# A change to a kernel

A Trainium2 kernel in raw Bass. Each change is traced through the code before it is run; then its result is given, and at the end why.

## The inputs

From the reference program:

~~~python
kernel_name = 'mk_gnn_preln_d2_gnn_r32_03bb27'
~~~

The reference program's inputs, by name, type and shape:

~~~text
x: float32 [3125, 256]
src: int32 [50000]
dst: int32 [50000]
edge_weight: float32 [50000]
L0_gnn_W: float32 [256, 256]
L0_gnn_b: float32 [256]
L1_gnn_Wq: float32 [256, 256]
L1_gnn_bq: float32 [256]
L1_gnn_Wk: float32 [256, 256]
L1_gnn_bk: float32 [256]
L1_gnn_Wv: float32 [256, 256]
L1_gnn_bv: float32 [256]
L1_gnn_Wskip: float32 [256, 256]
L1_gnn_bskip: float32 [256]
L1_gnn_Wo: float32 [256, 256]
L1_gnn_bo: float32 [256]
L1_gnn_W1: float32 [256, 1024]
L1_gnn_b1: float32 [1024]
L1_gnn_W2: float32 [1024, 256]
L1_gnn_b2: float32 [256]
L1_gnn_g1: float32 [256]
L1_gnn_be1: float32 [256]
L1_gnn_g2: float32 [256]
L1_gnn_be2: float32 [256]
~~~

## The kernel

This version passes the check below. Parts that the changes do not touch are left out, as marked.

~~~python
import concourse.bass as bass
from concourse import mybir
from concourse.alu_op_type import AluOpType as ALU
from contextlib import ExitStack
def gnn_two_layers(nc, a, out):
    f32, bf16, i32 = mybir.dt.float32, mybir.dt.bfloat16, mybir.dt.int32
    ACT = mybir.ActivationFunctionType
    AX = mybir.AxisListType
    P = 128
    N, D = a["x"].shape
    E = a["src"].shape[0]
    NT = -(-N // P)
# ... lines 13 to 15 left out
    T = -(-(-(-E // P) + NT) // (2 * CT)) * 2 * CT
    C = T // CT
# ... lines 18 to 20 left out
    TP = T // TG
# ... lines 22 to 24 left out
    FK = F // P
    DK = D // P
    AW = D + H
# ... lines 28 to 38 left out
    brk_rep = scratch("brk_rep", (T, H, 2 * P), f32)
    run_lin = scratch("run_lin", (2, T), f32)
    key_lin = scratch("key_lin", (T * P + P,), f32)
    brk_lin = scratch("brk_lin", (T * P + P,), f32)
    loc_lin = scratch("loc_lin", (T * P,), bf16)
    nt_lin = scratch("nt_lin", (T,), i32)
    sup_tab = scratch("sup_tab", (NT * P, D), f32)
    kv_tab = scratch("kv_tab", (NT * P, 2 * D), f32)
    x2_tab = scratch("x2_tab", (NT * P, D), f32)
    ctx = ExitStack()
    with ctx:
# ... lines 50 to 53 left out
        BIGR = sb("big_region", [P, 2 * CT * 2 * D])
        Xs = BIGR[:, 0:NT * D].rearrange("p (n d) -> p n d", d=D)
# ... lines 56 to 73 left out
        row = {}
        for k in ("bs", "bo", "b2", "g1", "be1", "g2", "be2"):
            row[k] = BIGR[:, o:o + D]
# ... lines 77 to 101 left out
        Hn, HT, SO = prep([2, D]), prep([2, D]), prep([2, 2 * D])
# ... lines 103 to 105 left out
        AB = prep([4, P])
# ... lines 107 to 117 left out
        ACC = sb("node_sums", [P, NT, AW])
        QHM = sb("queries", [P, NT, 2 * D], bf16)
        R = sb("edge_rows", [P, G4, 4, AW])
        A = sb("edge_to_node", [P, 2, 4, P])
        OT = sb("node_to_edge", [P, 2, 4, P], bf16)
# ... lines 123 to 126 left out
        src_e = sb("src_e", [P, T], i32)
        loc_e = sb("loc_e", [P, T])
        w_e = sb("w_e", [P, T])
        SRC = sb("chunk_src", [P, 2, CT], i32)
        LOC = sb("chunk_loc", [P, 2, CT])
# ... lines 132 to 135 left out
        run_f = sb("run_f", [H, T])
        run_b = sb("run_b", [H, T])
        run_br = sb("run_br", [H, T])
# ... lines 139 to 144 left out
        nt_row = sb("nt_row", [1, T], i32)
# ... lines 146 to 152 left out
        epsc = sb("epsc", [P, 1])
# ... lines 154 to 164 left out
        ST = sb("ln_stats", [P, NT, 6])
        MV = sb("ln_mv", [P, NT, 2])
        RS = sb("ln_rs", [P, NT])
        SD = sb("ln_sd", [P, NT])
        NM = sb("ln_nm", [P, NT])
        row["b0"], row["bq"] = sb("row_b0", [P, D]), sb("row_bq", [P, D])
        row_kv = sb("row_kv", [P, 2 * D])
        b1c = sb("b1c", [P, FK])
        c_d = sb("c_d", [H, 4])
# ... lines 174 to 179 stand in the diff
                eng.wait_ge(s, v)
        spare = {}
        def ge_alone(eng, s, v):
            if isinstance(v, int):
                ge(eng, s, v)
# ... lines 185 to 188 left out
            eng.wait_ge(S["consts"], 11)
            eng.wait_ge(s, spare[eng.engine])
        def held(eng, v):
            return v if isinstance(v, int) else eng.snap(v)
        def each_node_tile(eng, step):
            step(0, 0, 0)
            step(1, 1, 0)
            step(2, 0, 1)
            step(3, 1, 1)
            with eng.Fori(2, NT // 2) as i:
                step(2 * i, 0, i)
                step(2 * i + 1, 1, i)
            step(NT - 1, 0, NT // 2)
        def each_chunk(eng, step):
            step(0, 0)
            step(0, 1)
            with eng.Fori(1, C // 2) as i:
                step(i, 0)
                step(i, 1)
        def rows_done(eng, c, k):
            ge_alone(eng, S["r_ready" if k < 2 else "r_ready_2"], 2 * c + k % 2 + 1)
        def each_l1_step(eng, step):
            step(0, 0, True, 0)
            step(0, 1, True, 1)
            step(1, 0, True, 2)
            with eng.Fori(1, C // 2 - 1) as i:
                step(i, 1, True, 3)
                step(i + 1, 0, True, 3)
            step(C // 2 - 1, 1, True, 3)
            step(C // 2, 0, False, 3)
        def before(i, par):
            return (i, 0) if par else (i - 1, 1)
        def each_step(eng, parts):
            least, most = min(l for l, _ in parts), max(l for l, _ in parts)
            first, last = 3, NT - 1 - most
            last -= (last - first + 1) % 2
            def fixed(n):
                for lead, part in parts:
                    m = n + lead
                    if 0 <= m < NT:
                        part(m, m % 2, m // 2)
            for n in range(-most, first):
                fixed(n)
            with eng.Fori(first // 2, (last + 1) // 2) as i:
                for u in range(2):
                    for lead, part in parts:
                        k = first % 2 + u + lead
                        part(2 * i + k, k % 2, i + k // 2)
            for n in range(last + 1, NT - least):
                fixed(n)
        def node(t, n):
            return t[:, bass.ds(n, 1), :].rearrange("p a d -> p (a d)")
        def dma_load(eng, dst, src, s):
            eng.dma_start(dst, src).then_inc(s, 16)
        def flat(t):
            return t.rearrange("a b -> (a b)")
        def w_view(w):
# ... lines 246 to 254 stand in the diff
            max_moved last_f carry_f max_f carry_b max_b
            df_ready ex_ready c_diff c_exp c_sel_r cs_ready acc_scaled
            ob_ready ab_ready a1_ready r_ready r_ready_2 rden_ready ag_done ag_added cs_done
            fin_w den_ready f_h f_hb f_att f_pt f_hT f_skip f_sa f_sapt f_saT f_wo f_y f_st f_sd f_t
            f_z f_zb f_zpt f_zT f_ff1 f_relu f_ff2 f_y2 f_st2 f_sd2 f_t2 f_xb f_out
            """.split()
        S = {n: sem(n) for n in names}
# ... lines 262 to 287 left out
        @block.sync
        def _(sp):
            load = lambda dst, src, s: dma_load(sp, dst, src, s)
            load(dst_i[0:125, :], a["dst"].rearrange("(p n) -> p n", p=125), S["dst_in"])
            sp.wait_ge(S["zeroed"], 1)
# ... lines 293 to 302 stand in the diff
            with nc.allow_non_contiguous_dma(reason="one column per 128 biases, 4 KiB in all"):
                load(b1c[:, :], a["L1_gnn_b1"].rearrange("(m p) -> p m", p=P), S["fin_w"])
            def store_support(n, par, i):
                first = held(sp, n * P)
                sp.wait_ge(S["ln_so"], n + 1)
                sp.dma_start(sup_tab[bass.ds(first, P), :], SO[:, par, 0:D]).then_inc(so_stored[par], 16)
            each_node_tile(sp, store_support)
# ... lines 310 to 312 left out
            sp.dma_start(brk_lin[T * P:T * P + 1].rearrange("(a n) -> a n", a=1), edge_c[:, 1:2]
# ... lines 314 to 322 left out
            for v in range(2):
                for k in range(TG):
                    with nc.allow_non_contiguous_dma(reason="one number per edge tile"):
                        sp.dma_start(run_lin[v, k * TP:(k + 1) * TP].rearrange("(p n) -> p n", n=1),
                                       run2[0:TP, v, k:k + 1]).then_inc(S["breaks"], 16)
# ... lines 328 to 335 stand in the diff
                sp.dma_start(kv_tab[bass.ds(first, P), :], SO[:, par, :]).then_inc(kv_stored[par], 16)
            each_node_tile(sp, store_kv)
            sp.wait_ge(S["breaks"], REP_STORED)
            sp.wait_ge(kv_stored[0], 16 * (NT // 2 + 1))
            sp.wait_ge(kv_stored[1], 16 * (NT // 2))
            def load_chunk(i, par):
# ... lines 342 to 345 left out
                sp.dma_start(LB[:, par, :], loc_lin[bass.ds(first, CE)].partition_broadcast(P)
# ... lines 347 to 350 left out
                sp.dma_start(BRK[:, par, :], brk_rep.rearrange("t h j -> (t h) j")[bass.ds(first, P), :]
# ... lines 352 to 356 left out
            for k, n in (("bs", "bskip"), ("bo", "bo"), ("b2", "b2"), ("g1", "g1"), ("be1", "be1"),
                         ("g2", "g2"), ("be2", "be2")):
                load(row[k][:, :], a["L1_gnn_" + n].partition_broadcast(P), S["fin_w"])
            load(WS, w_view(a["L1_gnn_Wskip"]), S["fin_w"])
            load(WO, w_view(a["L1_gnn_Wo"]), S["fin_w"])
            load(W1, w_view(a["L1_gnn_W1"]), S["fin_w"])
            load(W2, w_view(a["L1_gnn_W2"]), S["fin_w"])
# ... lines 364 to 366 left out
            def load_x2(n, par, i):
                first = held(sp, n * P)
                ge(sp, S["f_h"], n - 1)
                sp.dma_start(fin["x2"][:, par, :], x2_tab[bass.ds(first, P), :]).then_inc(x2_in[par], 16)
            def load_xo(n, par, i):
                first = held(sp, n * P)
                ge(sp, S["f_out"], n - 1)
                sp.dma_start(fin["xo"][:, par, :], x2_tab[bass.ds(first, P), :]).then_inc(xo_in[par], 16)
            def store_out(n, par, i):
                first = held(sp, n * P)
                sp.wait_ge(S["f_out"], n + 1)
                if isinstance(n, int) and n == NT - 1:
                    sp.dma_start(out[NFULL * P:N, :], fin["out"][0:NREST, par, :]).then_inc(out_stored[par], 16)
                else:
                    sp.dma_start(out[bass.ds(first, P), :], fin["out"][:, par, :]).then_inc(out_stored[par], 16)
# ... lines 382 to 385 left out
        def _(pool):
            g = nc.gpsimd
            g.memset(Xs[:, NFULL, :], 0.0).then_inc(S["zeroed"], 1)
            g.memset(zpad[:, :], 0).then_inc(S["consts"], 1)
            g.memset(ident[:, :], 0.0).then_inc(S["consts"], 1)
            g.iota(iota_j[:, :], [[1, P]], base=0, channel_multiplier=0,
                   allow_small_or_imprecise_dtypes=True).then_inc(S["consts"], 1)
            g.iota(iota_p[:, :], [[0, 1]], base=0, channel_multiplier=1,
                   allow_small_or_imprecise_dtypes=True).then_inc(S["consts"], 1)
            g.iota(iota_t[:, :], [[TP, TG]], base=0, channel_multiplier=1,
                   allow_small_or_imprecise_dtypes=True).then_inc(S["consts"], 1)
            g.memset(ones[:, :], 1.0).then_inc(S["consts"], 1)
            g.memset(epsc[:, :], EPS).then_inc(S["consts"], 1)
            g.memset(edge_c[:, 0:1], -1.0).then_inc(S["consts"], 1)
            g.memset(edge_c[:, 1:2], -BIG).then_inc(S["consts"], 1)
            g.memset(below[:, :], -BIG).then_inc(S["consts"], 1)
            pool.wait_ge(S["consts"], 2)
            g.affine_select(out=ident[:, :], in_=ident[:, :], compare_op=ALU.not_equal, fill=1.0, base=0,
                            pattern=[[-1, P]], channel_multiplier=1).then_inc(S["consts"], 1)
            pool.wait_ge(S["consts"], 11)
            for dst, src, z in ((src_pad, a["src"], zpad[:, :]), (dst_pad, a["dst"], zpad[:, :]),
                                (w_pad, a["edge_weight"], zpad[:, :].bitcast(f32))):
# ... lines 408 to 414 stand in the diff
                for k in range(TG):
                    pool.indirect_dma_start(dst[0:TP, k, :], None, flat(src).rearrange("(a n) -> a n", a=1),
                                            bass.IndirectOffsetOnAxis(e0_i[0:TP, k:k + 1], 1)
                                            ).then_inc(S["rows_gathered"], 16)
            for k in range(TG):
# ... lines 420 to 435 left out
            def gather_support(i, par):
                c = 2 * i + par
                pool.wait_ge(S["staged0"], 3 * c + 1)
                for j in range(CT):
                    ge_alone(pool, S["l0_mm"], CT * (c - 1) + j + 1)
                    pool.indirect_dma_start(G0[:, j, :], None, sup_tab,
# ... lines 442 to 452 stand in the diff
                pool.wait_ge(S["ex_ready"], c + 1)
                j = par * CT + 4 * k
                g.tensor_tensor(R[:, k, :, 0:D].rearrange("p t (h d) -> p t h d", d=HD),
                                KV[:, j:j + 4, D:2 * D].rearrange("p t (h d) -> p t h d", d=HD),
                                EX[:, par, 4 * k:4 * k + 4, :].unsqueeze(3).to_broadcast([P, 4, H, HD]),
                                ALU.mult).then_inc(S["r_ready_2"], 1)
            def gather_kv(i, par):
                c = 2 * i + par
                later = not (isinstance(i, int) and i == 0)
                pool.wait_ge(S["staged_src"], c + 1)
                for j in range(CT):
                    if later and j % 4 == 0:
                        rows_done(pool, c - 2, j // 4)
                    pool.indirect_dma_start(KV[:, par * CT + j, :], None, kv_tab,
                                            bass.IndirectOffsetOnAxis(SRC[:, par, j:j + 1], 0)
                                            ).then_inc(landed[(par * CT + j) // 2], 16)
# ... lines 469 to 474 stand in the diff
            with pool.Fori(2, C // 2) as i:
                gather_kv(i, 0)
                gather_kv(i, 1)
            for par in range(2):
                for k in (2, 3):
                    rows(C // 2 - 1, par, k)
            pool.wait_ge(S["fin_w"], 12 * 16)
            pool.wait_ge(S["den_ready"], 2)
            def attention(n, par, i):
                ge(pool, S["f_sa"], n - 1)
                g.tensor_tensor(fin["att"][:, par, :].rearrange("p (h d) -> p h d", d=HD),
                                ACC[:, bass.ds(n, 1), 0:D].rearrange("p a (h d) -> p (a h) d", d=HD),
                                RD[:, bass.ds(n, 1), :].rearrange("p a h -> p (a h)").unsqueeze(2)
                                .to_broadcast([P, H, HD]), ALU.mult).then_inc(S["f_att"], 1)
                pool.wait_ge(S["f_att"], 2 * n + 1)
                g.tensor_tensor(fin["att"][:, par, :], fin["att"][:, par, :], row["bs"][:, :], ALU.add
                                ).then_inc(S["f_att"], 1)
            def rows_and_bias(n, par, i):
                pool.wait_ge(S["f_h"], n + 1)
                ge(pool, S["f_y"], n - 1)
                g.tensor_tensor(fin["hb"][:, par, :], fin["h"][:, par, :], row["bo"][:, :], ALU.add
                                ).then_inc(S["f_hb"], 1)
            def z_and_bias(n, par, i):
                pool.wait_ge(S["f_z"], n + 1)
                ge(pool, S["f_y2"], n - 1)
                g.tensor_tensor(fin["zb"][:, par, :], f1["z"][:, :], row["b2"][:, :], ALU.add
                                ).then_inc(S["f_zb"], 1)
            def x_and_bias(n, par, i):
                pool.wait_ge(xo_in[par], 16 * (i + 1))
                g.tensor_tensor(fin["xo"][:, par, :], fin["xo"][:, par, :], row["be2"][:, :], ALU.add
                                ).then_inc(S["f_xb"], 1)
            each_step(pool, [(2, attention), (-1, x_and_bias), (2, rows_and_bias), (1, z_and_bias)])
# ... lines 507 to 516 stand in the diff
                    ge(act, so_stored[par], 16 * i)
                    A_(SO[:, par, 0:D], ps[2 + par][:, 0:D], ACT.Copy).then_inc(S["ln_so"], 1)
                def split(m):
                    act.wait_ge(S["q_left"], 2 * m + 1)
                    A_(node(QHM, m)[:, 0:D], QF, ACT.Copy).then_inc(S["q_split"], 1)
                    act.wait_ge(S["q_left"], 2 * m + 2)
                    A_(node(QHM, m)[:, D:2 * D], QR, ACT.Copy).then_inc(S["q_split"], 1)
                def step(n, par, i):
                    if not (isinstance(n, int) and n == NT - 1):
                        norm(n + 1, 1 - par)
# ... lines 527 to 537 stand in the diff
                    evac(NT - 1, 0, NT // 2)
# ... lines 539 to 552 stand in the diff
                    act.wait_ge(lb_in[par], 16 * (i + 1))
                ge(act, S["ot_ready"], G)
                A_(OB.rearrange("p t e -> p (t e)"), LB[:, par, 4 * P * k:4 * P * (k + 1)], ACT.Abs,
                   bias=minus_p[:, :]).then_inc(S["ob_ready"], 1)
                act.wait_ge(S["ob_ready"], G + 1)
                ge(act, S["qe_done"], 2 * (G - 1))
                A_(OT[:, k % 2], OB[:, :, :], ACT.Relu, bias=1.0, scale=-1.0).then_inc(S["ot_ready"], 1)
            def edge_to_node(i, par, k):
# ... lines 561 to 564 left out
                for t in range(4):
                    last = A_(AB[:, t, :], iota_j[:, :], ACT.Abs, bias=LOC[:, par, 4 * k + t:4 * k + t + 1])
                last.then_inc(S["ab_ready"], 1)
                act.wait_ge(S["ab_ready"], G + 1)
                ge(act, S["ag_done"], 4 * (G - 1))
                A_(A[:, k % 2], AB[:, :, :], ACT.Relu, bias=1.0, scale=-1.0).then_inc(S["a1_ready"], 1)
            def denominators(i, par, k):
# ... lines 572 to 575 left out
                A_(R[:, k, :, D:AW], EX[:, par, 4 * k:4 * k + 4, :], ACT.Copy).then_inc(S["rden_ready"], 1)
            def l1_step(i, par, has_c, p):
                c = 2 * i + par
                pi, pp = before(i, par)
# ... lines 580 to 588 left out
                if p >= 1:
                    A_(LOC[:, pp, :], loc_e[:, bass.ds((c - 1) * CT, CT)], ACT.Copy, scale=-1.0
                       ).then_inc(S["staged_loc"], 1)
                    edge_to_node(pi, pp, 0)
                    if p >= 2:
                        act.wait_ge(S["c_diff"], 2 * (c - 1))
                        ge(act, S["cs_ready"], c - 2)
                        A_(c_s[:, pp:pp + 1], c_d[:, 2:3], ACT.Exp, scale=SCALE).then_inc(S["c_exp"], 1)
# ... lines 597 to 599 left out
                    A_(EX[:, pp], DF[:, :, :], ACT.Exp, scale=SCALE).then_inc(S["ex_ready"], 1)
# ... lines 601 to 603 left out
                if has_c and not (isinstance(i, int) and c == C - 1):
# ... lines 605 to 612 left out
            def rows_of(n, par, i):
# ... lines 614 to 616 left out
                A_(fin["h"][:, par, :], fin["x2"][:, par, :], ACT.Relu, bias=NM[:, bass.ds(n, 1)],
                   scale=RS[:, bass.ds(n, 1)]).then_inc(S["f_h"], 1)
            def rows_across(n, par, i):
                act.wait_ge(S["f_pt"], n + 1)
                ge(act, S["f_skip"], n)
                A_(f1["hT"][:, :], ps[0][:, 0:D], ACT.Copy).then_inc(S["f_hT"], 1)
            def attention_across(n, par, i):
                act.wait_ge(S["f_sapt"], n + 1)
                ge(act, S["f_wo"], n)
                A_(f1["saT"][:, :], ps[2][:, 0:D], ACT.Copy).then_inc(S["f_saT"], 1)
            def deviation(n, par, i):
                act.wait_ge(S["f_st"], 2 * (n + 1))
                ge(act, S["f_t"], 2 * n)
                A_(fsd[:, 0:1], fmv[:, 0, 1:2], ACT.Sqrt, bias=epsc[:, :]).then_inc(S["f_sd"], 1)
            def z_across(n, par, i):
                act.wait_ge(S["f_zpt"], n + 1)
                ge(act, S["f_ff1"], 2 * (n - 1))
                A_(fin["zT"][:, par, :], ps[4][:, 0:D], ACT.Copy).then_inc(S["f_zT"], 1)
            def relus(part):
                def half(n, par, i):
                    act.wait_ge(S["f_ff1"], 2 * n + part + 1)
                    ge(act, S["f_ff2"], n)
                    for m in range(4 * part, 4 * part + 4):
                        last = A_(F1[:, m, :], ps[5 + part][:, m % 4 * P:(m % 4 + 1) * P], ACT.Relu,
                                  bias=b1c[:, m:m + 1])
                    last.then_inc(S["f_relu"], 1)
                return half
            def deviation2(n, par, i):
                act.wait_ge(S["f_st2"], 2 * (n + 1))
                ge(act, S["f_t2"], 2 * n)
                A_(fsd[:, 1:2], fmv[:, 1, 1:2], ACT.Sqrt, bias=epsc[:, :]).then_inc(S["f_sd2"], 1)
# ... lines 648 to 651 left out
        @block.vector
        def _(dve):
            V = nc.vector
            chained = [0]
            def link(ins):
# ... lines 657 to 675 stand in the diff
                link(V.tensor_scalar(junk[0:125, :], dst_i[0:125, :], float(P * (b + 1)), None, ALU.is_lt,
                                     ALU.add, accum_out=cnt_p[0:125, b:b + 1]))
            V.tensor_scalar(minus_p[:, :], iota_p[:, :], -1.0, None, ALU.mult).then_inc(S["sel_ready"], 1)
            V.memset(TB[:, 0:1], 0.0)
            V.memset(OFF[:, 0:1], 0.0)
# ... lines 681 to 684 left out
            V.tensor_copy(sel_hT[:, :, :], ident[0:H, 0:H].unsqueeze(1).to_broadcast([H, CT, H])
                          ).then_inc(S["sel_ready"], 1)
            dve.wait_ge(S["total"], 1)
            link(V.tensor_copy(OFF[:, 1:NT + 1], ps[4][:, 0:NT]))
            link(V.tensor_tensor(nb[:, :], OFF[:, 1:NT + 1], OFF[:, 0:NT], ALU.subtract))
            link(V.tensor_scalar(nti[:, :], nb[:, :], 1.0 / P, (P - 1.0) / P - 0.5 + 1.0 / 512, ALU.mult, ALU.add))
            link(V.tensor_copy(ntf[:, :], nti[:, :]))
            link(V.tensor_tensor_scan(TB[:, 1:NT + 1], ones[:, 0:NT], ntf[:, :], 0.0, ALU.mult, ALU.add))
            link(V.scalar_tensor_tensor(Dd[:, :], TB[:, 0:NT], -float(P), OFF[:, 0:NT], ALU.mult, ALU.add))
            link(V.tensor_tensor(dD[:, 0:NT - 1], Dd[:, 1:NT], Dd[:, 0:NT - 1], ALU.subtract))
            B = [P, TG, NT - 1]
            def over_tiles(v):
                return v.unsqueeze(1).to_broadcast(B)
            link(V.tensor_tensor(ge_, iota_t[:, :].unsqueeze(2).to_broadcast(B), over_tiles(TB[:, 1:NT]), ALU.is_ge))
            link(V.tensor_tensor(ge2, ge_, over_tiles(dD[:, 0:NT - 1]), ALU.mult))
            link(V.tensor_tensor(ge3, ge_, over_tiles(nb[:, 1:NT]), ALU.mult))
# ... lines 701 to 703 left out
            link(V.scalar_tensor_tensor(s4["E0"][:, :], iota_t[:, :], float(P), s4["DD"][:, :], ALU.mult, ALU.add))
            link(V.scalar_tensor_tensor(s4["LEN"][:, :], s4["EE"][:, :], OFF[:, 1:2], s4["E0"][:, :],
                                        ALU.add, ALU.subtract))
            link(V.tensor_scalar(bk_i[:, :], s4["BK"][:, :], 1.0, None, ALU.mult))
            link(V.tensor_scalar(s4["B1"][:, :], s4["BK"][:, :], float(P), 1.0, ALU.mult, ALU.add))
# ... lines 709 to 715 stand in the diff
                                 over_edges(s4["LEN"]), ALU.is_lt))
            dve.wait_ge(S["rows_gathered"], 3 * TG * 16)
            V.scalar_tensor_tensor(key1[0:TP], dst_r[0:TP], 1.0, live[0:TP], ALU.add, ALU.mult
                                   ).then_inc(S["keys_ready"], 1)
            dve.wait_ge(S["keys_ready"], 1)
            link(V.tensor_tensor(loc_m[0:TP], key1[0:TP], over_edges(s4["B1"]), ALU.subtract))
            V.tensor_copy(loc_b[0:TP], loc_m[0:TP]).then_inc(S["keys_ready"], 1)
            V.tensor_copy(src_f[0:TP], src_r[0:TP]).then_inc(S["tr_in"], 1)
            dve.wait_ge(S["tr_out"], 1)
            V.tensor_copy(loc_e[:, :], ps[5][:, 0:T])
# ... lines 726 to 732 stand in the diff
                dve.load(regs, nt_row[0:1, bass.ds(first, 4)])
                return [dve.snap(r, min_val=0, max_val=NT - 1) for r in regs]
            def stage0(i, par):
                c = 2 * i + par
                cols = bass.ds(c * CT, CT)
# ... lines 738 to 740 left out
            def weights(i, par, k):
                c = 2 * i + par
                ge(dve, S["l0_mm"], CT * c + 4 * (k - 1))
                for t in range(4):
                    j = 4 * k + t
                    last = V.tensor_scalar(A[:, k % 2, t, :], iota_j[:, :], LOC[:, par, j:j + 1],
                                           WGT[:, par, j:j + 1], ALU.is_equal, ALU.mult)
                last.then_inc(S["onehot0"], 1)
            def sums0(i, par):
                c = 2 * i + par
                dve.wait_ge(S["staged0"], 3 * c + 3)
                if not (isinstance(i, int) and i == C // 2 - 1 and par):
                    stage0(i + par, 1 - par)
                weights(i, par, 0)
                for k in range(G4):
# ... lines 756 to 758 left out
                    for t in range(4):
                        n = c * CT + 4 * k + t
                        dve.wait_ge(S["l0_mm"], n + 1)
                        ge(dve, S["l0_added"], n)
                        s_ = ACC[:, bass.ds(nt[t], 1), 0:D].rearrange("p a d -> p (a d)")
                        V.tensor_tensor(s_, ps[t][:, 0:D], s_, ALU.add).then_inc(S["l0_added"], 1)
# ... lines 765 to 768 left out
            V.tensor_scalar(brk[0:TP], brk[0:TP], -BIG, None, ALU.mult).then_inc(S["brk_ready"], 1)
# ... lines 770 to 772 left out
            V.tensor_reduce(run2[0:TP, 0, :], brk[0:TP], AX.X, ALU.min)
            V.tensor_reduce(run2[0:TP, 1, :], brk_next[0:TP], AX.X, ALU.min).then_inc(S["next_ready"], 1)
            with dve.Fori(1, C // 2 - 1) as i:
                sums0(i, 0)
                sums0(i, 1)
# ... lines 778 to 790 stand in the diff
                V.tensor_tensor(QF, ps[2 + par][:, 0:D], row["bq"][:, :], ALU.add).then_inc(S["q_left"], 1)
                ge(dve, kv_stored[par], 16 * i)
                V.tensor_tensor(SO[:, par, :], ps[4 + par][:, :], row_kv[:, :], ALU.add).then_inc(S["ln_so"], 1)
                dve.wait_ge(S["q_split"], 2 * n + 1)
                V.tensor_tensor(QR, QF, node(QHM, n)[:, 0:D], ALU.subtract).then_inc(S["q_left"], 1)
                dve.wait_ge(S["q_split"], 2 * n + 2)
                V.tensor_tensor(node(QLO, n), QR, node(QHM, n)[:, D:2 * D], ALU.subtract)
            dve.wait_ge(S["breaks"], RUN_IN)
            each_node_tile(dve, biases)
            V.tensor_copy(run_br[:, :], run_b[:, ::-1]).then_inc(S["sel_ready"], 1)
            def stage_src(i, par):
                V.tensor_copy(SRC[:, par, :], src_e[:, bass.ds((2 * i + par) * CT, CT)]).then_inc(S["staged_src"], 1)
            def products(i, par, u):
# ... lines 804 to 807 left out
                V.tensor_tensor(PR[u % 2], KV[:, par * CT + 2 * u:par * CT + 2 * u + 2, 0:D],
                                ps[u % 2][:, :].rearrange("p (t d) -> p t d", d=D), ALU.mult
# ... lines 810 to 823 left out
            def forward_1(i, par, part):
                c = 2 * i + par
                if part == 0:
# ... lines 827 to 829 left out
                else:
                    dve.wait_ge(S["last_f"], 2 * c + 1)
                    V.tensor_scalar(ends[:, 0, :], sel_t[:, :], F1s[:, P - 1:P], None, ALU.mult
                                    ).then_inc(S["last_f"], 1)
            def forward_2(i, par, carried):
# ... lines 835 to 838 left out
                V.tensor_tensor_scan(cf[:, par, :], run_f[:, bass.ds(c * CT, CT)], ps[3][0:H, 128:128 + CT],
                                     first, ALU.add, ALU.max).then_inc(S["carry_f"], 1)
            def pick_start(k, at_, done, before_, part):
                if part == 0:
                    V.tensor_tensor(pick[:, k, :], ps[3][:, at_:at_ + CT], sel_t[:, :], ALU.mult).then_inc(done, 1)
# ... lines 844 to 846 left out
            def forward_3(i, par, part):
                c = 2 * i + par
                if part == 0:
                    dve.wait_ge(S["max_moved"], 6 * c + 3)
                if part < 2:
                    pick_start(0, 160, S["max_f"], 5 * c, part)
                    return
                dve.wait_ge(S["max_f"], 5 * c + part)
                if part == 2:
                    scan(F2s, BRK[:, par, 0:P], ps[2][:, 0:P], start[:, 0:1], False).then_inc(S["max_f"], 1)
                elif part == 3:
                    scan(B1s, BRK[:, par, P:2 * P], F2s, -BIG, True).then_inc(S["max_f"], 1)
                else:
                    V.tensor_scalar(ends[:, 1, :], sel_t[:, :], B1s[:, 0:1], None, ALU.mult).then_inc(S["max_f"], 1)
            def backward_2(i, par):
# ... lines 862 to 864 left out
                V.tensor_tensor_scan(cb[:, par, 0:CT][:, ::-1], run_br[:, bass.ds(T - (c + 1) * CT, CT)],
                                     ps[3][0:H, 192:192 + CT][:, ::-1], -BIG, ALU.add, ALU.max
                                     ).then_inc(S["carry_b"], 1)
            def backward_3(i, par, part):
                c = 2 * i + par
                if part == 0:
                    dve.wait_ge(S["max_moved"], 6 * c + 5)
                if part < 2:
                    pick_start(1, 224, S["max_b"], 3 * c, part)
# ... lines 874 to 876 left out
            def carry(i, par, part):
                c = 2 * i + par
                if part == 0:
# ... lines 880 to 882 left out
                else:
                    dve.wait_ge(S["c_diff"], 2 * c - 1)
                    ge(dve, S["c_exp"], c - 1)
                    V.scalar_tensor_tensor(c_d[:, 2:3], BRK[0:H, par, 0:1], 0.0, c_d[:, 0:1], ALU.is_equal, ALU.mult
                                           ).then_inc(S["c_diff"], 1)
            def carry_diag(i, par):
                c = 2 * i + par
                dve.wait_ge(S["c_exp"], c)
                V.scalar_tensor_tensor(c_diag[:, par, :], ident[0:H, 0:H], c_s[:, par:par + 1], ident[0:H, 0:H],
                                       ALU.mult, ALU.subtract).then_inc(S["cs_ready"], 1)
# ... lines 893 to 898 left out
            def rows(i, par, k):
# ... lines 900 to 903 left out
                V.tensor_tensor(R[:, k, :, 0:D].rearrange("p t (h d) -> p t h d", d=HD),
                                KV[:, j:j + 4, D:2 * D].rearrange("p t (h d) -> p t h d", d=HD),
                                EX[:, par, 4 * k:4 * k + 4, :].unsqueeze(3).to_broadcast([P, 4, H, HD]),
                                ALU.mult).then_inc(S["r_ready"], 1)
            def rescale(i, par):
# ... lines 909 to 912 left out
                s_ = ACC[:, bass.ds(nt, 1), 0:D].rearrange("p a (h d) -> p (a h) d", d=HD)
                V.scalar_tensor_tensor(s_, ps[2][:, 256:256 + H].unsqueeze(2).to_broadcast([P, H, HD]), 1.0, s_,
                                       ALU.add, ALU.mult).then_inc(S["acc_scaled"], 1)
                d_ = ACC[:, bass.ds(nt, 1), D:AW].rearrange("p a h -> p (a h)")
                V.scalar_tensor_tensor(d_, ps[2][:, 256:256 + H], 1.0, d_, ALU.add, ALU.mult).then_inc(S["acc_scaled"], 1)
            def add(i, par, k, ts):
# ... lines 919 to 923 left out
                for t in ts:
# ... lines 925 to 927 left out
                    s_ = ACC[:, bass.ds(nt_of[t], 1), :].rearrange("p a d -> p (a d)")
                    V.tensor_tensor(s_, ps[4 + t][:, 0:AW], s_, ALU.add).then_inc(S["ag_added"], 1)
            nt_of = [0] * 4
            def l1_step(i, par, has_c, p):
                pi, pp = before(i, par)
# ... lines 933 to 941 left out
                def y(f, *args):
                    if p >= 1:
                        f(pi, pp, *args)
                def z(f, *args):
                    if p >= 2:
# ... lines 947 to 952 stand in the diff
                y(forward_2, p >= 2), m(1), a(1, 0), y(forward_3, 0), l(1), y(forward_3, 1), a(1, 1)
                y(forward_3, 2), m(2), y(forward_3, 3), a(1, 2), y(forward_3, 4), l(2), a(1, 3)
                y(backward_2), m(3), a(2, 0), y(backward_3, 0), l(3), y(backward_3, 1), a(2, 1)
# ... lines 956 to 962 stand in the diff
            add(C // 2 - 1, 1, 0, [2, 3])
            for k in range(1, G4):
                add(C // 2 - 1, 1, k, range(4))
            def stats(k, src, ready, st, sd_used):
                def part(n, par, i):
                    dve.wait_ge(ready, n + 1)
                    ge(dve, sd_used, n)
                    V.bn_stats(fst[:, k, :], fin[src][:, par, :]).then_inc(st, 1)
                    ge_alone(dve, st, 2 * n + 1)
                    V.bn_aggr(fmv[:, k, :], fst[:, k, :]).then_inc(st, 1)
                return part
# ... lines 974 to 989 left out
            def norm1(n, par, i):
                dve.wait_ge(S["f_sd"], n + 1)
                V.reciprocal(frs[:, 0:1], fsd[:, 0:1]).then_inc(S["f_t"], 1)
                V.scalar_tensor_tensor(f1["t"][:, :], fin["y"][:, par, :], fmv[:, 0, 0:1], row["g1"][:, :],
                                       ALU.subtract, ALU.mult).then_inc(S["f_t"], 1)
# ... lines 995 to 997 left out
                V.scalar_tensor_tensor(f1["z"][:, :], f1["t"][:, :], frs[:, 0:1], row["be1"][:, :],
                                       ALU.mult, ALU.add).then_inc(S["f_z"], 1)
            def norm2(n, par, i):
                dve.wait_ge(S["f_sd2"], n + 1)
                V.reciprocal(frs[:, 1:2], fsd[:, 1:2]).then_inc(S["f_t2"], 1)
                V.scalar_tensor_tensor(f1["t2"][:, :], fin["y2"][:, par, :], fmv[:, 1, 0:1], row["g2"][:, :],
                                       ALU.subtract, ALU.mult).then_inc(S["f_t2"], 1)
# ... lines 1005 to 1007 left out
                V.scalar_tensor_tensor(fin["out"][:, par, :], f1["t2"][:, :], frs[:, 1:2], fin["xo"][:, par, :],
                                       ALU.mult, ALU.add).then_inc(S["f_out"], 1)
            dve.wait_ge(S["ag_added"], T)
            V.tensor_scalar(RD[:, :, :], ACC[:, :, D:AW], 1e-16, None, ALU.add).then_inc(S["den_ready"], 1)
            dve.wait_ge(S["den_ready"], 1)
            V.reciprocal(RD[:, :, :], RD[:, :, :]).then_inc(S["den_ready"], 1)
# ... lines 1014 to 1017 left out
        def _(pe):
            mm, tr = nc.tensor.matmul, nc.tensor.transpose
            pe.wait_ge(S["consts"], 11)
            pe.wait_ge(S["chain"], NT)
            mm(ps[4][:, 0:NT], ones[0:125, :], cnt_p[0:125, :], start=True, stop=True).then_inc(S["total"], 1)
            def node_products(before, products):
                def product(m, par):
                    pe.wait_ge(S["ln_ht"], before + m + 1)
                    ge(pe, S["ln_so"], before + m - 1)
                    for bank, w, width in products:
                        for k in range(DK):
                            last = mm(ps[bank + par][:, 0:width], HT[:, par, k * P:(k + 1) * P], w[:, k, :],
                                      start=(k == 0), stop=(k == DK - 1))
                    last.then_inc(S["ln_mm"], 1)
                def step(n, par, i):
                    pe.wait_ge(S["ln_h"], before + n + 1)
                    ge(pe, S["ln_ht"], before + n - 1)
                    for k in range(DK):
                        last = tr(ps[par][:, k * P:(k + 1) * P], Hn[:, par, k * P:(k + 1) * P], ident[:, :])
                    last.then_inc(S["ln_pt"], 1)
                    if not (isinstance(n, int) and n == 0):
                        product(n - 1, 1 - par)
                each_node_tile(pe, step)
                product(NT - 1, 0)
            pe.wait_ge(S["w0_in"], 16)
            node_products(0, [(2, W0, D)])
            pe.wait_ge(S["tr_in"], 1)
            for bank, t_ in ((5, loc_m), (6, src_f), (7, w_r.bitcast(f32))):
                for k in range(TG):
                    last = tr(ps[bank][:, k * TP:(k + 1) * TP], t_[0:TP, k, :], ident[0:TP, 0:TP])
            last.then_inc(S["tr_out"], 1)
            pe.wait_ge(S["ln_so"], NT)
            def sums0(i, par):
                c = 2 * i + par
                for j in range(CT):
                    n = CT * c + j
                    if j % 4 == 0:
                        pe.wait_ge(S["onehot0"], G4 * c + j // 4 + 1)
                    if j % 2 == 0:
                        pe.wait_ge(landed[j // 2], 32 * (c + 1))
                    ge(pe, S["l0_added"], n - 3)
# ... lines 1059 to 1065 stand in the diff
            regs = [pe.alloc_register(f"pe_nt{k}") for k in range(4)]
            nt_of = [0] * 4
            def queries(i, par, u):
                c = 2 * i + par
                k = u // 2
                if u % 2 == 0:
                    pe.load(regs, nt_row[0:1, bass.ds(c * CT + 4 * k, 4)])
# ... lines 1073 to 1075 left out
                for t in range(2):
                    e = 2 * (u % 2) + t
                    parts = (node(QHM, nt_of[e])[:, 0:D], node(QHM, nt_of[e])[:, D:2 * D], node(QLO, nt_of[e]))
                    for x, part in enumerate(parts):
                        last = mm(ps[u % 2][:, t * D:(t + 1) * D], OT[:, k % 2, e, :], part,
                                  start=(x == 0), stop=(x == 2))
                last.then_inc(S["qe_done"], 1)
# ... lines 1083 to 1124 left out
            def l1_step(i, par, has_c, p):
                c = 2 * i + par
                pi, pp = before(i, par)
# ... lines 1128 to 1154 left out
                has_next = has_c and not (isinstance(i, int) and c == C - 1)
# ... lines 1156 to 1169 left out
            def across(bank, t_, s_):
                for k in range(DK):
                    last = tr(ps[bank][:, k * P:(k + 1) * P], t_[:, k * P:(k + 1) * P], ident[:, :])
                last.then_inc(s_, 1)
            def times(bank, tT, w, s_):
                for k in range(DK):
                    last = mm(ps[bank][:, 0:D], tT[:, k * P:(k + 1) * P], w[:, k, :], start=(k == 0), stop=(k == DK - 1))
                last.then_inc(s_, 1)
# ... lines 1178 to 1197 left out
            def up(part):
                def half(n, par, i):
                    pe.wait_ge(S["f_zT"], n + 1)
                    ge(pe, S["f_relu"], 2 * (n - 1) + part + 1)
                    for m in range(4 * part, 4 * part + 4):
                        for k in range(DK):
                            last = mm(ps[5 + part][:, m % 4 * P:(m % 4 + 1) * P], W1[:, k, m * P:(m + 1) * P],
                                      fin["zT"][:, par, k * P:(k + 1) * P], start=(k == 0), stop=(k == DK - 1))
                    last.then_inc(S["f_ff1"], 1)
                return half
            def down(part):
                def half(n, par, i):
                    if part == 0:
                        ge(pe, S["f_y2"], n)
                    pe.wait_ge(S["f_relu"], 2 * n + part + 1)
                    for m in range(4 * part, 4 * part + 4):
                        last = mm(ps[7][:, 0:D], F1[:, m, :], W2[:, m, :], start=(m == 0), stop=(m == FK - 1))
                    if part:
                        last.then_inc(S["f_ff2"], 1)
                return half
            pe.wait_ge(S["fin_w"], 12 * 16)
            pe.wait_ge(S["ag_added"], T)
# ... lines 1220 to 1237 left out
~~~

## The check

Each version is built for the chip and then run in the instruction-level simulator with its race detector on. The run must end, and the outputs must be finite and agree with the reference within bounds. A version can fail by a data race, a semaphore race, a deadlock, NaN or inf, wrong values, a read of memory that it has not written, or a refusal by the build. The simulator fills memory that was never written with NaN and refuses most reads of bytes that still belong to an earlier tile. The race detector takes semaphore waits and drains, with what follows from them, as order. Queue order serves between TensorE's matmuls and transposes, except in the row-tile case below; on another engine it does not order a compute instruction's write after an earlier compute instruction's read, whatever the distance. It also counts as data races, when nothing orders them, two engines on one PSUM bank and 32-partition quadrant, reads included; two matmuls from different row tiles of one tiling mode into one bank and quadrant; and two Pool instructions in which different Q7 cores both read or both write the same 16 partitions, the cores being counted from each operand's start partition. A wait on an engine's compute instruction covers its earlier compute instructions. Most reads of SBUF or PSUM bytes last written under another tensor's name are refused, padding included.

## Change 1, to the kernel above

~~~diff
--- before.py
+++ after.py
@@ -174,6 +174,7 @@
         c_s = sb("c_s", [H, 2])
         c_sel = sb("c_sel", [H, 2, P])
         c_diag = sb("c_diag", [H, 2, H])
+        LN_PARTS = (slice(0, 5), slice(5, NT))
         ps = [ctx.enter_context(nc.psum_tensor(f"ps{i}", [P, 512], f32)) for i in range(8)]
         def ge(eng, s, v):
             if not (isinstance(v, int) and v <= 0):
@@ -246,9 +247,9 @@
             return w.rearrange("(k p) n -> p k n", p=P)
         def tiles_of(lin, first):
             return lin[first:first + T * P].rearrange("(g p j) -> p g j", g=TG, j=P)
-        names = """consts zeroed x_in dst_in w0_in rows_in pads_in total chain rows_gathered
+        names = """consts zeroed x_in dst_in w0_in b0_in rows_in pads_in total chain rows_gathered
             e0_ready keys_ready prepared breaks brk_ready next_ready sel_ready
-            tr_in tr_out edges_ready x2_ready x2_stored acc_clear
+            tr_in tr_out edges_ready acc_set x2_stored acc_clear
             stat stats_ready sd_ready ln_ready ln_h ln_pt ln_ht ln_mm ln_so
             q_left q_split staged0 onehot0 l0_mm l0_added
             staged_src staged_loc ot_ready qe_done prod_done logit_pairs
@@ -293,10 +294,10 @@
             load(Xs[:, 0:NFULL, :], a["x"][0:NFULL * P, :].rearrange("(n p) d -> p n d", p=P), S["x_in"])
             load(Xs[0:NREST, NFULL, :], a["x"][NFULL * P:N, :], S["x_in"])
             load(W0, w_view(a["L0_gnn_W"]), S["w0_in"])
+            load(row["b0"][:, :], a["L0_gnn_b"].partition_broadcast(P), S["b0_in"])
             load(WQKV[:, :, 0:D], w_view(a["L1_gnn_Wq"]), S["rows_in"])
             load(WQKV[:, :, D:2 * D], w_view(a["L1_gnn_Wk"]), S["rows_in"])
             load(WQKV[:, :, 2 * D:3 * D], w_view(a["L1_gnn_Wv"]), S["rows_in"])
-            load(row["b0"][:, :], a["L0_gnn_b"].partition_broadcast(P), S["rows_in"])
             load(row["bq"][:, :], a["L1_gnn_bq"].partition_broadcast(P), S["rows_in"])
             load(row_kv[:, 0:D], a["L1_gnn_bk"].partition_broadcast(P), S["rows_in"])
             load(row_kv[:, D:2 * D], a["L1_gnn_bv"].partition_broadcast(P), S["rows_in"])
@@ -328,8 +329,8 @@
             sp.wait_ge(S["breaks"], RUN_STORED)
             sp.dma_start(run_f[:, :], run_lin[0, :].partition_broadcast(H)).then_inc(S["breaks"], 16)
             sp.dma_start(run_b[:, :], run_lin[1, :].partition_broadcast(H)).then_inc(S["breaks"], 16)
-            sp.wait_ge(S["x2_ready"], 2)
-            sp.dma_start(x2_tab.rearrange("(n p) d -> p n d", p=P), Xs).then_inc(S["x2_stored"], 16)
+            sp.wait_ge(S["l0_added"], T)
+            sp.dma_start(x2_tab.rearrange("(n p) d -> p n d", p=P), ACC[:, :, 0:D]).then_inc(S["x2_stored"], 16)
             def store_kv(n, par, i):
                 first = held(sp, n * P)
                 sp.wait_ge(S["ln_so"], NT + n + 1)
@@ -408,7 +409,6 @@
                 pool.dma_start(flat(dst)[0:E].rearrange("(p n) -> p n", p=125),
                                src.rearrange("(p n) -> p n", p=125)).then_inc(S["pads_in"], 16)
                 pool.dma_start(flat(dst)[E:EPAD].rearrange("(p n) -> p n", p=1), z).then_inc(S["pads_in"], 16)
-            g.memset(ACC[:, :, :], 0.0).then_inc(S["acc_clear"], 1)
             pool.wait_ge(S["pads_in"], 6 * 16)
             pool.wait_ge(S["e0_ready"], 1)
             for dst, src in ((dst_r, dst_pad), (src_r, src_pad), (w_r, w_pad)):
@@ -442,11 +442,8 @@
                                             bass.IndirectOffsetOnAxis(SRC[:, par, j:j + 1], 0)
                                             ).then_inc(landed[j // 2], 16)
             each_chunk(pool, gather_support)
-            pool.wait_ge(S["x2_ready"], 2)
-            g.memset(ACC[:, :, :], 0.0).then_inc(S["acc_clear"], 1)
             pool.wait_ge(kv_stored[0], 16 * (NT // 2 + 1))
             pool.wait_ge(kv_stored[1], 16 * (NT // 2))
-            pool.wait_ge(S["x2_stored"], 16)
             def rows(i, par, k):
                 c = 2 * i + par
                 ge(pool, S["ag_done"], CT * (c - 1) + 4 * (k + 1))
@@ -469,6 +466,9 @@
                     if later and j in (3, 7):
                         rows(i - 1, par, 2 + j // 4)
             gather_kv(0, 0)
+            pool.wait_ge(S["x2_stored"], 16)
+            pool.wait_ge(S["ln_h"], 2 * NT)
+            g.memset(ACC[:, :, :], 0.0).then_inc(S["acc_clear"], 1)
             gather_kv(0, 1)
             gather_kv(1, 0)
             gather_kv(1, 1)
@@ -507,10 +507,14 @@
         @block.scalar
         def _(act):
             A_ = nc.scalar.activation
-            def node_acts(before, copy_out):
+            def node_acts(before, rows, copy_out):
+                def deviations(k):
+                    act.wait_ge(S["stats_ready"], 2 * (before // NT) + k + 1)
+                    A_(SD[:, LN_PARTS[k]], MV[:, LN_PARTS[k], 1], ACT.Sqrt, bias=epsc[:, :]).then_inc(S["sd_ready"], 1)
+                    act.wait_ge(S["ln_ready"], 4 * (before // NT) + 2 * (k + 1))
                 def norm(n, par):
                     ge(act, S["ln_pt"], before + n - 1)
-                    A_(Hn[:, par, :], node(Xs, n), ACT.Relu, bias=NM[:, bass.ds(n, 1)],
+                    A_(Hn[:, par, :], node(rows, n), ACT.Relu, bias=NM[:, bass.ds(n, 1)],
                        scale=RS[:, bass.ds(n, 1)]).then_inc(S["ln_h"], 1)
                 def evac(m, par, i):
                     act.wait_ge(S["ln_mm"], m + 1)
@@ -527,11 +531,14 @@
                     act.wait_ge(S["ln_pt"], before + n + 1)
                     ge(act, S["ln_mm"], before + n - 1)
                     A_(HT[:, par, :], ps[par][:, 0:D], ACT.Copy).then_inc(S["ln_ht"], 1)
+                    if isinstance(n, int) and n == 1:
+                        deviations(1)
                     if not (isinstance(n, int) and n == 0):
                         if copy_out:
                             evac(n - 1, 1 - par, i if par else i - 1)
                         else:
                             split(n - 1)
+                deviations(0)
                 norm(0, 0)
                 each_node_tile(act, step)
                 if copy_out:
@@ -539,14 +546,8 @@
                 else:
                     split(NT - 1)
             act.wait_ge(S["consts"], 11)
-            act.wait_ge(S["stats_ready"], 1)
-            A_(SD[:, :], MV[:, :, 1], ACT.Sqrt, bias=epsc[:, :]).then_inc(S["sd_ready"], 1)
-            act.wait_ge(S["ln_ready"], 2)
-            node_acts(0, True)
-            act.wait_ge(S["stats_ready"], 2)
-            A_(SD[:, :], MV[:, :, 1], ACT.Sqrt, bias=epsc[:, :]).then_inc(S["sd_ready"], 1)
-            act.wait_ge(S["ln_ready"], 4)
-            node_acts(NT, False)
+            node_acts(0, Xs, True)
+            node_acts(NT, ACC[:, :, 0:D], False)
             def node_to_edge(i, par, k):
                 G = G4 * (2 * i + par) + k
                 if k == 0:
@@ -657,19 +658,20 @@
                 chained[0] += 1
                 ins.then_inc(S["chain"], 1)
                 dve.wait_ge(S["chain"], chained[0])
-            def layer_norm_stats(before):
-                with dve.Fori(0, NT) as n:
-                    V.bn_stats(node(ST, n), node(Xs, n)).then_inc(S["stat"], 1)
-                dve.wait_ge(S["stat"], (before + 1) * NT)
-                for n in range(NT):
-                    last = V.bn_aggr(MV[:, n, :], ST[:, n, :])
-                last.then_inc(S["stats_ready"], 1)
-                dve.wait_ge(S["sd_ready"], before + 1)
-                dve.wait_ge(S["stats_ready"], before + 1)
-                V.reciprocal(RS[:, :], SD[:, :]).then_inc(S["ln_ready"], 1)
-                dve.wait_ge(S["ln_ready"], 2 * before + 1)
-                V.scalar_tensor_tensor(NM[:, :], MV[:, :, 0], -1.0, RS[:, :], ALU.mult, ALU.mult
-                                       ).then_inc(S["ln_ready"], 1)
+            def layer_norm_stats(before, rows):
+                for k, part in enumerate(LN_PARTS):
+                    for n in range(part.start, part.stop):
+                        V.bn_stats(ST[:, n, :], rows[:, n, :]).then_inc(S["stat"], 1)
+                    dve.wait_ge(S["stat"], before * NT + part.stop)
+                    for n in range(part.start, part.stop):
+                        last = V.bn_aggr(MV[:, n, :], ST[:, n, :])
+                    last.then_inc(S["stats_ready"], 1)
+                    dve.wait_ge(S["sd_ready"], 2 * before + k + 1)
+                    dve.wait_ge(S["stats_ready"], 2 * before + k + 1)
+                    V.reciprocal(RS[:, part], SD[:, part]).then_inc(S["ln_ready"], 1)
+                    dve.wait_ge(S["ln_ready"], 4 * before + 2 * k + 1)
+                    V.scalar_tensor_tensor(NM[:, part], MV[:, part, 0], -1.0, RS[:, part], ALU.mult, ALU.mult
+                                           ).then_inc(S["ln_ready"], 1)
             dve.wait_ge(S["consts"], 11)
             dve.wait_ge(S["dst_in"], 16)
             for b in range(NT):
@@ -709,7 +711,10 @@
             link(V.tensor_scalar(e0_i[:, :], s4["E0"][:, :], float(E), None, ALU.min))
             V.memset(junk[:, 0:1], 0.0).then_inc(S["e0_ready"], 1)
             dve.wait_ge(S["x_in"], 32)
-            layer_norm_stats(0)
+            layer_norm_stats(0, Xs)
+            dve.wait_ge(S["b0_in"], 16)
+            V.tensor_tensor(ACC[:, :, 0:D], Xs, row["b0"][:, :].unsqueeze(1).to_broadcast([P, NT, D]), ALU.add
+                            ).then_inc(S["acc_set"], 1)
             def over_edges(v):
                 return v[0:TP, :].unsqueeze(2).to_broadcast([TP, TG, P])
             link(V.tensor_tensor(live[0:TP], iota_j[0:TP, :].unsqueeze(1).to_broadcast([TP, TG, P]),
@@ -726,7 +731,7 @@
             V.tensor_copy(src_e[:, :], ps[6][:, 0:T])
             V.tensor_copy(w_e[:, :], ps[7][:, 0:T]).then_inc(S["edges_ready"], 1)
             dve.wait_ge(S["edges_ready"], 1)
-            dve.wait_ge(S["acc_clear"], 1)
+            dve.wait_ge(S["acc_set"], 1)
             dve.wait_ge(S["prepared"], NT_IN)
             regs = [dve.alloc_register(f"dve_nt{k}") for k in range(4)]
             def node_tiles(first):
@@ -778,13 +783,8 @@
             sums0(C // 2 - 1, 0)
             sums0(C // 2 - 1, 1)
             dve.wait_ge(S["l0_added"], T)
-            V.tensor_tensor(Xs, Xs, ACC[:, :, 0:D], ALU.add).then_inc(S["x2_ready"], 1)
-            dve.wait_ge(S["x2_ready"], 1)
-            dve.wait_ge(S["rows_in"], 7 * 16)
-            V.tensor_tensor(Xs, Xs, row["b0"][:, :].unsqueeze(1).to_broadcast([P, NT, D]), ALU.add
-                            ).then_inc(S["x2_ready"], 1)
-            dve.wait_ge(S["x2_ready"], 2)
-            layer_norm_stats(1)
+            layer_norm_stats(1, ACC[:, :, 0:D])
+            dve.wait_ge(S["rows_in"], 6 * 16)
             def biases(n, par, i):
                 dve.wait_ge(S["ln_mm"], NT + n + 1)
                 ge(dve, S["q_split"], 2 * n)
@@ -947,6 +947,8 @@
                         f(pi, pp, *args)
                 if has_c and not (isinstance(i, int) and 2 * i + par == C - 1):
                     stage_src(i + par, 1 - par)
+                if p == 1:
+                    dve.wait_ge(S["acc_clear"], 1)
                 m(0), y(forward_1, 0), a(0, 2), y(forward_1, 1), l(0), a(0, 3)
                 if has_c:
                     first_loc(i, par)
@@ -956,7 +958,6 @@
                 y(backward_3, 2), z(carry, 0), m(4), z(carry, 1), a(2, 2), l(4), a(2, 3), y(minus_max)
                 m(5), a(3, 0), y(rows, 0), z(carry_diag), a(3, 1), l(5), a(3, 2), y(rows, 1), a(3, 3)
                 m(6), z(rescale), l(6), y(add, 0, [0]), m(7), y(add, 0, [1]), l(7)
-            dve.wait_ge(S["acc_clear"], 2)
             dve.wait_ge(S["sel_ready"], 5)
             stage_src(0, 0)
             each_l1_step(dve, l1_step)
@@ -1059,7 +1060,7 @@
                     mm(ps[j % 4][:, 0:D], A[:, j // 4 % 2, j % 4, :], G0[:, j, :], start=True, stop=True
                        ).then_inc(S["l0_mm"], 1)
             each_chunk(pe, sums0)
-            pe.wait_ge(S["rows_in"], 7 * 16)
+            pe.wait_ge(S["rows_in"], 6 * 16)
             pe.wait_ge(S["l0_added"], T)
             node_products(NT, [(2, WQKV[:, :, 0:D], D), (4, WQKV[:, :, D:3 * D], 2 * D)])
             pe.wait_ge(S["ln_so"], 2 * NT)
~~~

### Trace

1. Hunks in order.
 - `LN_PARTS = (slice(0, 5), slice(5, NT))` splits the layer-norm columns.
 - Names: `b0_in` is added and `acc_set` replaces `x2_ready`.
 - SP: the `row["b0"]` load moves onto `b0_in`, leaving six loads on `rows_in`.
 - SP: the x2 store waits `l0_added` T and reads `ACC[:, :, 0:D]` instead of `Xs`.
 - Pool: both old ACC memsets and two waits go. One memset now stands between `gather_kv(0, 0)` and `gather_kv(0, 1)`, behind `x2_stored` and `ln_h` 2·NT.
 - ACT: `node_acts` takes `rows` and does the square roots in two parts.
 - DVE: `layer_norm_stats` works in two parts. ACC is set to `Xs + b0` early, the x2 additions are removed, and the `acc_clear` wait moves into `l1_step` at `p == 1`.
 - DVE and PE: the `rows_in` bound becomes 6·16.

2. `rows_in`: the remaining loads are WQ, WK, WV, bq, bk and bv, six in all, so 96. Both printed waits ask for 6·16, so all six have landed. `b0_in` has one DMA, so 16 means it has landed. SP issues it behind only the `zeroed` wait and earlier loads, so DVE is not held in a cycle.

3. Does the new ACC content equal the old x2? DVE writes `Xs + b0` into columns 0:D, `sums0` adds each tile's product, and the result is x + b0 + sums. Only fp32 addition order changes. Rows past NREST of the last tile come from Pool's zero memset of `Xs[:, NFULL, :]`, whose landing SP awaits before loading, and DVE waits `x_in` 32.

4. First writers of ACC. `sums0` reads columns 0:D, written by the new `tensor_tensor`, with `dve.wait_ge(S["acc_set"], 1)` before the loop. Columns D:AW stay unwritten until Pool's memset. Does anyone read them sooner? Stats, norm and x2 store all name 0:D; the denominators are touched only by layer-1 `rescale` and `add`, taken up in step 9.

5. Layer-norm counts. Layer 0: `stat` reaches 5, then NT; `stats_ready` 1, 2; `sd_ready` 1, 2; `ln_ready` 1, 2, 3, 4. Layer 1: `stat` NT+5, 2·NT; `stats_ready` 3, 4; `sd_ready` 3, 4; `ln_ready` 5 to 8. ACT waits `2 * (before // NT) + k + 1` (1, 2, 3, 4) and `4 * (before // NT) + 2 * (k + 1)` (2, 4, 6, 8). DVE waits `4 * before + 2 * k + 1` (1, 3, 5, 7). All agree.

6. Can the split deadlock? DVE in part 1 waits `sd_ready` 2, which ACT gives at the end of step 1.
 - ACT by hand: deviations(0), norm 0; step 0 does norm 1, waits `ln_pt` 1, writes HT; step 1 does norm 2, waits `ln_pt` 2, writes HT, then deviations(1).
 - PE step 1 needs `ln_h` 2 and transposes before `product(0)`, so `ln_pt` 2 arrives without DVE.
 - In layer 1, ACT step 1 asks `ln_mm` NT+0, already reached by layer 0, and `ln_pt` NT+2. PE needs `ln_h` NT+2 and `ln_ht` NT. Neither needs `biases`, which DVE reaches later; `split(0)` comes after deviations(1).
 No cycle appears.

7. Does any norm read a column too early? Norms 0 to 2 precede deviations(1); norms 3 and 4 come in steps 2 and 3; norm 5 is issued in step 4, the loop's first trip at i = 2. The `ln_ready` wait for part 1 stands in step 1, so norm 5 to NT-1 are covered. While ACT reads columns 0 to 2 of RS and NM, DVE writes columns 5 and up: disjoint bytes.

8. Reuse of ST, MV, SD, RS, NM in layer 1. DVE starts them after `l0_added` T. That rests on `l0_mm`, which PE issues after `ln_so` NT, hence after every layer-0 norm and square root. DVE's own earlier reads are covered too: its last NM instruction increments `ln_ready` 4, which ACT waited on before norm 5, inside the same chain. A write after an earlier read therefore has a semaphore path, as needed off TensorE.

9. The moved memset, the riskiest access. Its earlier users, beside DVE's first write `Xs + b0`, which its sums follow behind `acc_set`:
 - DVE's sums are ordered by `l0_added` T, then the SP store, then `x2_stored`.
 - The SP store reads are ordered by `x2_stored` 16; the Trainium skill's DMA page says the full 16 means all engines have finished.
 - ACT's reads are ordered by `ln_h` 2·NT.
 - DVE's `bn_stats` reads are ordered through `stat`, `stats_ready` and ACT to `ln_h`.
 Later users: layer-1 DVE accesses and, behind `den_ready` 2, Pool's `attention`. `step(0, 0, True, 0)` calls no `y` or `z` function, and `step(0, 1, True, 1)` waits `acc_clear` 1 before its `m(0)`, ahead of the first `y(add, 0, [0])`. The body of `a` is left out; the printed pipeline has it finish the tiles of an older chunk, whose first two tiles are added at the end of a `p >= 1` step.

10. Does removing Pool's waits expose `BIGR`? `Xs` is a view of it, and KV's place is in left-out lines; its size matches `2 * CT * 2 * D`. If KV lies there, `gather_kv(0, 0)` now overwrites Xs before `x2_stored`. But the store reads ACC now. The Xs readers (stats 0, ACC init, layer-0 norms) precede `kv_stored` in full, which Pool still awaits: that count follows layer-1 `biases` on DVE, after `acc_set` was waited on.

11. Does the memset between gathers hang? `gather_kv(0, 0)` needs `staged_src` 1, given by `stage_src(0, 0)`, no longer behind `acc_clear`. The memset's two waits rest on SP, ACT and layer-1 work already done. `gather_kv(0, 1)` needs `staged_src` 2, which DVE issues at the start of step (0, 0). At step (0, 1) DVE stages chunk 2 before its `acc_clear` wait, and Pool's memset precedes nothing that chunk 0's printed products need. The progress closes. Rewriting SRC for chunks 0 and 1 is safe: layer 0's chunk gathers had landed before `l0_added` T.

12. x2_tab readers: `load_x2` follows left-out lines on SP. The old Pool path from `x2_stored` through layer 1 survives, now by memset, `acc_clear`, DVE adds and `ag_added`. Whether 364 to 366 hold a direct wait is not visible.

13. Legality. `node(ACC[:, :, 0:D], n)` flattens an axis of size one, the form already used on ACC. The store's last dimension is contiguous, D elements. `ACC, Xs, broadcast` is an SBUF-only DVE add like the removed one. Pool's memset is in SBUF. One semaphore more is added; the total cannot be formed from printed lines. No new PSUM access arises.

14. Weighing: no fault was found on printed lines. The riskiest access is `g.memset(ACC[:, :, :], 0.0)`, closed behind it by `x2_stored` and `ln_h` 2·NT and ahead of it by DVE's `acc_clear` wait at `p == 1`. The forecast is that the version passes; the residual risk lies in left-out lines that may touch ACC or the renamed semaphores.

Verdict before the run: it passes the check (chance of passing: 88 in 100).

### Result

The version passed the check.

## Why change 1 passed

A near version deadlocked:

~~~text
DeadlockException: Deadlock detected!
simulate(): machine quiescent with 8 timeline(s) still parked — deadlock:
  Core 0: DVE waits for ACT, ACT waits for DVE.
  The program has branches, so an instruction said to be still to come may never run.
  Core 0: DVE is stuck at I-4120 (EventSemaphore, just before kernel.py:673): sd_ready (Sem126) is 3 and must be >= 4. ACT I-1528 (Activation, kernel.py:513) would add 1, but comes 2 instructions after I-1524, where ACT is stuck.
[cut]
~~~

From that version to this one:

~~~diff
--- before.py
+++ after.py
@@ -532,4 +532,6 @@
                     ge(act, S["ln_mm"], before + n - 1)
                     A_(HT[:, par, :], ps[par][:, 0:D], ACT.Copy).then_inc(S["ln_ht"], 1)
+                    if isinstance(n, int) and n == 1:
+                        deviations(1)
                     if not (isinstance(n, int) and n == 0):
                         if copy_out:
@@ -537,11 +539,7 @@
                         else:
                             split(n - 1)
-                def step_and_deviations(n, par, i):
-                    step(n, par, i)
-                    if isinstance(n, int) and n == 1:
-                        deviations(1)
                 deviations(0)
                 norm(0, 0)
-                each_node_tile(act, step_and_deviations)
+                each_node_tile(act, step)
                 if copy_out:
                     evac(NT - 1, 0, NT // 2)
@@ -950,4 +948,6 @@
                 if has_c and not (isinstance(i, int) and 2 * i + par == C - 1):
                     stage_src(i + par, 1 - par)
+                if p == 1:
+                    dve.wait_ge(S["acc_clear"], 1)
                 m(0), y(forward_1, 0), a(0, 2), y(forward_1, 1), l(0), a(0, 3)
                 if has_c:
@@ -959,5 +959,4 @@
                 m(5), a(3, 0), y(rows, 0), z(carry_diag), a(3, 1), l(5), a(3, 2), y(rows, 1), a(3, 3)
                 m(6), z(rescale), l(6), y(add, 0, [0]), m(7), y(add, 0, [1]), l(7)
-            dve.wait_ge(S["acc_clear"], 1)
             dve.wait_ge(S["sel_ready"], 5)
             stage_src(0, 0)
~~~

The easiest place to break is ACT's step 1 of the second layer norm. There `split(0)` waits `act.wait_ge(S["q_left"], 2 * m + 1)`, which is 1, and DVE gives that only in `biases`, after `layer_norm_stats` has ended. That function first needs `sd_ready` 4 from `deviations(1)`. In the passing version `deviations(1)` stands before `split(n - 1)`, so the root is issued first. The waits ahead of it in that step, `ln_pt` NT+2 and `ln_mm` NT, and its own, `stats_ready` 4, need no `biases`.

The near version called `deviations(1)` after the whole `step`, hence after `split(0)`. Its message fits: DVE has `sd_ready` 3 and needs 4, and the root, I-1528, comes 2 instructions after I-1524. The stuck I-1524 is likely the first copy of `split(0)`. An engine's stream runs in order, so this is a cycle.

A second cycle stood there, not run: DVE waited `acc_clear` 1 before `stage_src(0, 0)`, while Pool's memset follows `gather_kv(0, 0)`, which waits `staged_src` 1. Moving that wait to `p == 1` breaks it and still orders the memset before the printed `add` calls.

The deciding rule comes from the code's waits, confirmed by the message.

The trace in hindsight. The forecast was right. Step 6 decided it with "`split(0)` comes after deviations(1)"; step 11 closed the `acc_clear` cycle. Step 6 also says `sd_ready` 2 comes "at the end of step 1": false, since `deviations(1)` stands before `evac` or `split` in that step, and at the end it deadlocks in layer 1. Step 4 says columns D:AW are "touched only by layer-1 `rescale` and `add`": false, `RD` is also computed from `ACC[:, :, D:AW]`, after `ag_added` T. Step 7 says "While ACT reads columns 0 to 2 of RS and NM, DVE writes columns 5 and up": false, DVE writes those columns only after `sd_ready` 2 (4 in layer 1), which ACT gives after norms 0 to 2, so the two do not overlap. The recounted semaphore values in steps 5 to 8 hold. Steps 9 (body of `a`), 10 (KV's place) and 12 (SP's wait before `load_x2`) rested on left-out lines; the pass settles those doubts for the check, not for the chip.

To carry over. When a step is inserted into an engine's pipelined stream so that another engine can go on, check that no earlier wait in that stream needs work the other engine does only afterwards. Do the same for a wait moved ahead of the staging its producer needs.
